# A change to a kernel

A Trainium2 kernel in raw Bass. Each change is traced through the code before it is run; then its result is given, and at the end why.

## The inputs

From the reference program:

~~~python
kernel_name = 'mk_gnn_resnorm_d4_gnn_r8_a44f54'
~~~

The reference program's inputs, by name, type and shape:

~~~text
x: float32 [6250, 128]
src: int32 [206250]
dst: int32 [206250]
edge_attr_64: float32 [206250, 64]
L0_gnn_W1: float32 [320, 128]
L0_gnn_b1: float32 [128]
L0_gnn_W2: float32 [128, 128]
L0_gnn_b2: float32 [128]
L0_gnn_U1: float32 [256, 128]
L0_gnn_c1: float32 [128]
L0_gnn_U2: float32 [128, 128]
L0_gnn_c2: float32 [128]
L0_gnn_gamma: float32 [128]
L0_gnn_beta: float32 [128]
L1_gnn_W: float32 [128, 128]
L1_gnn_att_src: float32 [4, 32]
L1_gnn_att_dst: float32 [4, 32]
L1_gnn_gat_bias: float32 [128]
L1_gnn_skip_W: float32 [128, 128]
L1_gnn_skip_b: float32 [128]
L1_gnn_ln_g: float32 [128]
L1_gnn_ln_b: float32 [128]
L2_gnn_W_src: float32 [128, 128]
L2_gnn_b_src: float32 [128]
L2_gnn_W_dst: float32 [128, 128]
L2_gnn_b_dst: float32 [128]
L2_gnn_W_val: float32 [128, 128]
L2_gnn_b_val: float32 [128]
L2_gnn_attn_l: float32 [4, 32]
L2_gnn_attn_r: float32 [4, 32]
L3_gnn_W: float32 [128, 128]
L3_gnn_att_src: float32 [8, 16]
L3_gnn_att_dst: float32 [8, 16]
L3_gnn_bias: float32 [128]
L3_gnn_gamma: float32 [128]
L3_gnn_beta: float32 [128]
~~~

## The kernel

This version passes the check below. Parts that the changes do not touch are left out, as marked.

~~~python
import concourse.bass as bass
from concourse import mybir
from contextlib import ExitStack
def gnn_program(nc, A, out):
    fp32 = mybir.dt.float32
    i32 = mybir.dt.int32
    ALU = mybir.AluOpType
    ACT = mybir.ActivationFunctionType
    AX = mybir.AxisListType
    P = 128
    N = out.shape[0]
    E = A["edge_attr_64"].shape[1]
    ED = A["edge_attr_64"].shape[0]
    K = A["src"].shape[2]
    CH = A["src"].shape[0]
    TILES = K * CH
    PAIRS = CH // 2
    PIECES = 4
    PIECE = TILES // PIECES
    WIN = 32
    BLK = 512
    NP = A["x"].shape[0]
    NBLK = NP // BLK
    Q = BLK // P
    GR = -(-K // 4)
    LAYERS = 4
    HEADS = [1, 4, 4, 8]
    HM = max(HEADS)
    BIG = float(2 ** 100)
# ... lines 30 to 32 left out
    def tiles_of(g):
        return min(4, K - 4 * g)
    ctx = ExitStack()
    with ctx:
        def sb(name, shape, dt=fp32):
            return ctx.enter_context(nc.sbuf_tensor(name, shape, dt))
        def sem(name):
            return ctx.enter_context(nc.semaphore(name))
        def pair(name):
            return [sem(f"{name}{b}") for b in range(2)]
        def dram(name, shape, dt=fp32):
            return nc.dram_tensor(name, shape, dt, kind="Internal").ap()
        width = [P] + [P + h for h in HEADS[1:]]
        rows = [dram(f"rows{l}", (NP, width[l])) for l in range(LAYERS)]
# ... lines 47 to 57 stand in the diff
        row_head = {h: sb(f"row_head{h}", [P, h]) for h in (4, 8)}
        row_tile = {h: sb(f"row_tile{h}", [P, K]) for h in (4, 8)}
# ... lines 60 to 65 stand in the diff
        join = sb("join", [HM, 2, 2, K])
        wtab = sb("wtab", [P, 2, K * P])
# ... lines 68 to 72 left out
        cdiag = sb("cdiag", [HM, HM * K])
        notfirst = sb("notfirst", [P, K])
# ... lines 75 to 91 stand in the diff
        mv = sb("mv", [P, Q, 2])
        rstd = sb("rstd", [P, Q])
        bnst = sb("bnst", [P, NBLK, 6])
# ... lines 95 to 97 left out
        w1e = sb("w1e", [ED, P])
# ... lines 99 to 117 left out
        skipb = sb("skipb", [P, 1])
# ... lines 119 to 130 stand in the diff
        step = sem("vector_setup_step")
        setup_pe = sem("setup_products_ready")
        setup_copied = sem("setup_products_copied")
        tables_in = sem("edge_tables_stored")
        gathered = [pair(f"gathered_l{l}_") for l in range(LAYERS)]
        win_loaded = [pair(f"windows_loaded_l{l}_") for l in range(LAYERS)]
        idx_loaded = pair("indices_loaded")
        ef_loaded = pair("edge_features_loaded")
        brk_loaded = pair("breaks_loaded")
        messages = pair("messages_ready")
# ... lines 141 to 146 stand in the diff
        pre_added = pair("preactivation_added")
        hidden = sem("hidden_ready")
# ... lines 149 to 153 left out
        dst_ready = pair("target_scores_ready")
        vec = sem("vector_score_step")
# ... lines 156 to 162 stand in the diff
        agg_in, agg_out, agg_copied = (sem(f"aggregate_{w}") for w in ("ready", "multiplied", "copied"))
# ... lines 164 to 169 stand in the diff
        new_ready, new_kept = sem("new_features_ready"), sem("new_features_kept")
        new_turned, new_copied = sem("new_features_turned"), sem("new_features_copied")
        tab_out, tab_ready, stored = sem("table_rows_multiplied"), sem("table_rows_ready"), sem("table_rows_stored")
# ... lines 173 to 175 left out
        N_BUILT = 10
        STEP_FIRST, STEP_ATT, STEP_TABLES, STEP_END = 1, 3, 13, 22
        VEC = 6
        def chunks(l, i, b):
# ... lines 180 to 185 stand in the diff
            return (l - 1) * PAIRS + i
        def blocks(layers, l, k):
            return NBLK * sum(m < l for m in layers) + k
# ... lines 189 to 193 left out
        def _(sp):
# ... lines 195 to 235 left out
            for l in range(LAYERS):
# ... lines 237 to 241 left out
                H = HEADS[l]
                with sp.Fori(0, PAIRS) as i:
                    for b in range(2):
                        t0 = (2 * i + b) * K
                        sp.wait_ge(gathered[l][b], 16 * K * i)
                        sp.dma_start(idx[:, b, :], A["src"][bass.ds(2 * i + b, 1), :, :]
# ... lines 248 to 254 stand in the diff
                            sp.wait_ge(messages[b], guses(l, i))
# ... lines 256 to 260 left out
                        _, first = nc.values_load_multi_w_load_instructions(
                            base_i[0:1, bass.ds(t0, K)], engines=(sp.engine,), min_val=0, max_val=N,
# ... lines 263 to 272 stand in the diff
                             rowsof(new)).then_inc(final, 16)
            sp.wait_ge(new_ready, blocks(MID, 3, NBLK))
# ... lines 275 to 279 left out
        def _(pool):
# ... lines 281 to 302 left out
            def node_norms(l, k):
                for j in range(NORMS[l]):
                    pool.wait_ge(var_ready, norms_before(l, k) + j + 1)
                    nc.gpsimd.tensor_tensor(rstd[:, :], varn[:, :], minus_half[:, :], ALU.pow).then_inc(rstd_ready, 1)
            for l in range(LAYERS):
                if l:
                    with pool.Fori(0, NBLK) as k:
                        node_norms(l - 1, k)
                with pool.Fori(0, PAIRS) as i:
                    for b in range(2):
                        pool.wait_ge(idx_loaded[b], 16 * (uses(l, i) + 1))
                        if l == 0:
                            pool.wait_ge(summed[b], uses(l, i))
                        else:
                            pool.wait_ge(messages[b], guses(l, i))
                            if l == 1:
                                pool.wait_ge(summed[b], PAIRS)
                        pool.wait_ge(stored, 32 * NBLK * (l + 1))
                        for t in range(K):
                            nc.gpsimd.indirect_dma_start(
                                G[:, b, t, 0:width[l]], None, rows[l],
                                bass.IndirectOffsetOnAxis(idx[:, b, t:t + 1], 0)).then_inc(gathered[l][b], 16)
# ... lines 325 to 329 left out
        def _(pe):
# ... lines 331 to 334 left out
            for k in range(4):
                nc.tensor.matmul(ps_mT[:, k * P:(k + 1) * P], ones[0:1, :], rowv[0:1, k, :], start=True, stop=True)
# ... lines 337 to 350 stand in the diff
                    last = nc.tensor.transpose(dst[:, q * P:(q + 1) * P], src[:, q * P:(q + 1) * P], ident[:, :])
                last.then_inc(signal, 1)
            def node_block(l, k):
                pe.wait_ge(x_in, blocks(ALL, l, k) + 1)
# ... lines 355 to 360 stand in the diff
                    nc.tensor.matmul(pn_a, rowv[0:1, RW["L0_gnn_b2"], :], f2[0:1, :], start=False,
# ... lines 362 to 377 left out
                if l < 3:
# ... lines 379 to 385 left out
                    for q in range(Q):
                        last = nc.tensor.matmul(pn_tab[:, q, 0:cw], xt[:, q * P:(q + 1) * P], w[:, :],
                                                start=True, stop=bias is None)
                        if bias is not None:
                            last = nc.tensor.matmul(pn_tab[:, q, 0:cw], ones[0:1, :], brow[0:1, bias, 0:cw],
# ... lines 391 to 393 left out
            def turn_membership(l, i, b):
                pe.wait_ge(memb_ready, chunks(l, i, b) + 1)
                pe.wait_ge(memb_copied, chunks(l, i, b))
                for g in range(GR):
                    n = tiles_of(g) * WIN
# ... lines 399 to 405 stand in the diff
                pe.wait_ge(win_loaded[l][b], 16 * K * (i + 1))
# ... lines 407 to 430 stand in the diff
                pe.wait_ge(sc_copied, g_ + 1)
                pe.wait_ge(run_ready, g_)
# ... lines 433 to 437 left out
                pe.wait_ge(seg_all, g_ + 1)
# ... lines 439 to 446 stand in the diff
                for g in range(GR):
                    n = tiles_of(g)
                    last = nc.tensor.matmul(ps_e[:, O_DST + 4 * g * H:O_DST + (4 * g + n) * H],
                                            membT[0:n * WIN, g * P:(g + 1) * P],
                                            wtab[0:n * WIN, b, g * BLK:g * BLK + n * H], start=True, stop=True)
                last.then_inc(dst_ready[b], 1)
# ... lines 453 to 483 stand in the diff
        def _(act):
            act.wait_ge(loaded, 16 * N_LOADS)
            act.wait_ge(setup_copied, 1)
            def copy(dst, src):
                return nc.scalar.activation(dst, src, ACT.Copy)
            def node_block(l, k):
                n = blocks((l,), l, k)
                xk = xn[:, bass.ds(k * Q, Q), :]
                if l == -1:
                    act.wait_ge(new_turned, k)
# ... lines 494 to 499 stand in the diff
                    copy(xt, pn_t).then_inc(old_copied, 1)
# ... lines 501 to 505 left out
                if l == 1:
                    act.wait_ge(self_diff, n + 1)
                    nc.scalar.activation(share[:, 4 * BLK:6 * BLK], share[:, 4 * BLK:6 * BLK],
                                         ACT.Exp).then_inc(self_exp, 1)
# ... lines 510 to 516 stand in the diff
                    copy(xt, pn_t).then_inc(new_copied, 1)
# ... lines 518 to 521 left out
                    cw = (w1 if l == -1 else wext[l + 1]).shape[1]
# ... lines 523 to 529 stand in the diff
                copy(membT[0:n, full:full + P], ps_mT[0:n, full:full + P]).then_inc(memb_copied, 1)
            def edge_mlp(l, i, b):
                c = chunks(l, i, b)
                copy_membership(l, i, b)
                for g in range(GR):
                    act.wait_ge(pre_added[g % 2], (GR // 2) * c + g // 2 + 1)
                    m = msg[:, b, 4 * g:4 * g + tiles_of(g), :]
                    nc.scalar.activation(m, m, ACT.Relu).then_inc(hidden, 1)
            def edge_attention(l, i, b):
                g_ = gchunks(l, i, b)
                H = HEADS[l]
                JH = K * H
                act.wait_ge(gathered[l][b], 16 * K * (i + 1))
                act.wait_ge(diff_ready, g_)
                copy(sflat[:, 0:JH].rearrange("p (h k) -> p h k", h=H),
                     G[:, b, :, P:P + H].rearrange("p k h -> p h k")).then_inc(sc_copied, 1)
                copy_membership(l, i, b)
                act.wait_ge(diff_ready, g_ + 1)
# ... lines 548 to 569 stand in the diff
        def _(dve):
            done = [0]
            def link(ins):
                done[0] += 1
                ins.then_inc(step, 1)
# ... lines 575 to 581 stand in the diff
            for k, (h, name) in enumerate(((4, "L1_gnn_att_src"), (4, "L1_gnn_att_dst"), (4, "L2_gnn_attn_l"),
# ... lines 583 to 585 left out
            for h in (4, 8):
                nc.vector.tensor_reduce(row_tile[h][:, :],
# ... lines 588 to 594 stand in the diff
            link(nc.vector.tensor_tensor(rel[:, :].rearrange("p (a n) -> p a n", a=PIECES),
# ... lines 596 to 614 left out
            link(nc.vector.tensor_scalar(single, single, 1.0, BIG, ALU.subtract, ALU.mult))
# ... lines 616 to 622 stand in the diff
                nc.vector.tensor_copy(wext[l][:, P:P + 2 * H].rearrange("p (a h) -> p a h", a=2),
                                      ps_e[:, k * HM:(k + 2) * HM].rearrange("p (a h) -> p a h", a=2)[:, :, 0:H])
# ... lines 625 to 630 stand in the diff
            nc.vector.tensor_copy(brow[0:1, 1, P:P + 8], ps_e[0:1, 64:72]).then_inc(setup_copied, 1)
            count = [0]
            def node_loop(l, steps, body):
                start = count[0]
                with dve.Fori(0, NBLK) as k:
                    count[0] = start + steps * k
                    made = [0]
                    def then(ins):
                        made[0] += 1
                        ins.then_inc(nvec, 1)
                        dve.wait_ge(nvec, start + steps * k + made[0])
                    body(l, k, then)
                    assert made[0] == steps, (l, made)
                count[0] = start + steps * NBLK
            norms = [0]
            def stretch(a):
                return a.unsqueeze(2).to_broadcast([P, Q, P])
            def layer_norm(then, src, dst):
                for q in range(Q):
                    o = nc.vector.bn_stats(stats[:, q, :], src[:, q, :])
                then(o)
                dve.wait_ge(built, N_BUILT)
                for q in range(Q):
                    o = nc.vector.bn_aggr(mv[:, q, :], stats[:, q, :])
                then(o)
                nc.vector.tensor_scalar(varn[:, :], mv[:, :, 1], EPS_LN, None, ALU.add).then_inc(var_ready, 1)
# ... lines 657 to 660 left out
            def node_block(l, k, then):
# ... lines 662 to 676 stand in the diff
                if l == 1:
# ... lines 678 to 699 left out
                if l == 2:
                    then(ts(f1, a_wgt, 1e-30, None, ALU.max))
                    then(nc.vector.reciprocal(f1, f1))
                    dve.wait_ge(feat_turned, m)
# ... lines 704 to 710 stand in the diff
                    then(layer_norm(then, src, t3))
# ... lines 712 to 723 left out
                    dve.wait_ge(final, 16 * k)
# ... lines 725 to 735 stand in the diff
                w = win_iota[:, :].unsqueeze(1).to_broadcast([P, K, WIN])
                nc.vector.tensor_tensor(memb[:, b, :].rearrange("p (k w) -> p k w", k=K), r, w,
                                        ALU.is_equal).then_inc(memb_ready, 1)
            def edge_mlp(l, i, b):
                c = chunks(l, i, b)
                make_membership(l, i, b)
                dve.wait_ge(gathered[l][b], 16 * K * (i + 1))
                for g in range(GR):
                    n = tiles_of(g)
                    dve.wait_ge(pre_ready[g % 2], (GR // 2) * c + g // 2 + 1)
                    nc.vector.tensor_tensor(msg[:, b, 4 * g:4 * g + n, :], G[:, b, 4 * g:4 * g + n, 0:P],
                                            ps_pre[g % 2][:, 0:n * P].rearrange("p (k f) -> p k f", k=n),
                                            ALU.add).then_inc(pre_added[g % 2], 1)
            def edge_attention(l, i, b):
                g_ = gchunks(l, i, b)
                H = HEADS[l]
                JH = K * H
                tt, ts, stt = nc.vector.tensor_tensor, nc.vector.tensor_scalar, nc.vector.scalar_tensor_tensor
                v0 = VEC * g_
                tiles = bass.ds((2 * i + b) * K, K)
                make_membership(l, i, b)
                ts(notfirst[:, :], rel[:, tiles], 0.0, -BIG, ALU.not_equal, ALU.mult).then_inc(vec, 1)
                dve.wait_ge(brk_loaded[b], 16 * sum((HEADS[m] + 1) * PAIRS for m in range(1, l))
                            + 16 * (H + 1) * (i + 1))
                dve.wait_ge(sc_turned, g_ + 1)
                dve.wait_ge(seg_turned, g_)
                nc.vector.tensor_tensor_scan(segm[0:JH, :], brk[0:JH, b, :], ps_t[0:JH, 0:P], -BIG,
                                             ALU.add, ALU.max).then_inc(seg_fwd, 1)
                dve.wait_ge(seg_fwd, g_ + 1)
                dve.wait_ge(last_ready, g_)
                ts(lastm[0:JH, 0:H], row_head[H][0:JH, :], segm[0:JH, P - 1:P], None,
                   ALU.mult).then_inc(last_masked, 1)
                body = segm[0:JH, 0:P - 1][:, ::-1]
                nc.vector.tensor_tensor_scan(body, brk[0:JH, b, 1:P][:, ::-1], body, segm[0:JH, P - 1:P],
                                             ALU.add, ALU.max).then_inc(seg_all, 1)
            def edge_scores(l, i, b):
                g_ = gchunks(l, i, b)
                H = HEADS[l]
# ... lines 774 to 791 left out
                dst = ps_e[:, O_DST:O_DST + JH].rearrange("p (k h) -> p h k", h=H)
# ... lines 793 to 798 left out
                tt(s[2], s[1], ps_e[:, O_SEG:O_SEG + JH], ALU.max).then_inc(vec, 1)
# ... lines 800 to 807 stand in the diff
                dve.wait_ge(vec, v0 + 5)
# ... lines 809 to 814 left out
            def edge_messages(l, i, b):
                g_ = gchunks(l, i, b)
# ... lines 817 to 833 stand in the diff
                if l:
                    dve.wait_ge(fac_ready, gchunks(l, i, b) + 1)
# ... lines 836 to 865 stand in the diff
                    nc.vector.memset(wtab[:, :, :], 0.0).then_inc(wtab_clear, 1)
                if l:
# ... lines 868 to 884 stand in the diff
            left = N - (NBLK - 1) * BLK
            nth = [start]
            def then(ins):
# ... lines 888 to 894 stand in the diff
            then(nc.vector.tensor_tensor(bnsc[:, 0:1], bnsc[:, 0:1], col("L3_gnn_gamma"), ALU.mult))
# ... lines 896 to 906 left out
    P, K = 128, 13
# ... lines 908 to 910 left out
    chunks = -(-edges // (P * K))
# ... lines 912 to 919 left out
    dst = _lay(a["dst"], pad, n)
# ... lines 921 to 933 left out
~~~

## The check

Each version is built for the chip and then run in the instruction-level simulator with its race detector on. The run must end, and the outputs must be finite and agree with the reference within bounds. A version can fail by a data race, a semaphore race, a deadlock, NaN or inf, wrong values, a read of memory that it has not written, or a refusal by the build. The simulator fills memory that was never written with NaN and refuses most reads of bytes that still belong to an earlier tile.

## Change 1, to the kernel above

~~~diff
--- before.py
+++ after.py
@@ -47,11 +47,14 @@
         wins = [dram(f"wins{l}", (NP, P if l == 0 else HEADS[l])) for l in range(LAYERS)]
         breaks = dram("breaks", (TILES, P))
         joins = dram("joins", (2, TILES))
-        acc = sb("acc", [P, 3, NP])
+        acc = sb("acc", [P, NP])
+        hacc = sb("hacc", [WIN + HM, NP])
         xn = sb("xn", [P, NP // P, P])
         base_i = sb("base_i", [P, TILES], i32)
         rel = sb("rel", [P, TILES])
         ident = sb("ident", [P, P])
+        spread = sb("spread", [HM, 2, P])
+        masks = {4: sb("masks4", [P, 2, 4]), 8: sb("masks8", [P, 2, 8])}
         ones = sb("ones", [P, P])
         win_iota = sb("win_iota", [P, WIN])
         head_of = {4: sb("head4", [P, 4]), 8: sb("head8", [P, 8])}
@@ -60,6 +63,7 @@
         G = sb("G", [P, 2, K, ROW])
         idx = sb("idx", [P, 2, K], i32)
         msg = sb("msg", [P, 2, K, P])
+        prob = sb("prob", [P, 2, K * HM])
         memb = sb("memb", [P, 2, K * WIN])
         membT = sb("membT", [P, GR * P])
         brk = sb("brk", [P, 2, P])
@@ -75,17 +79,16 @@
         scores = sb("scores", [P, 3, K * HM])
         diff = sb("diff", [P, 2, K * HM])
         prow = sb("prow", [1, K * HM])
-        maxf = sb("maxf", [P, K * HM])
-        facm = sb("facm", [P, K * HM])
-        fac = sb("fac", [P, 2, K])
-        share = sb("share", [P, max(12 * BLK, 4 * TILES, 3 * K * P)])
-        ef = share[0:ED, 0:2 * K * P].rearrange("p (b n) -> p b n", b=2)
-        prob = share[:, 0:2 * K * P].rearrange("p (b n) -> p b n", b=2)
-        maxe = share[:, 2 * K * P:3 * K * P]
+        maxf = sb("maxf", [P, 2, K * HM])
+        facm = sb("facm", [P, 2, K * HM])
+        fac = sb("fac", [P, 2, 2, K])
+        share = sb("share", [P, max(12 * BLK, 4 * TILES)])
+        lhs = share[0:ED + WIN, 0:2 * K * P].rearrange("p (b n) -> p b n", b=2)
         xt, f1, f2, f3, f4, f5, feat, old, tmp, new = (share[:, k * BLK:(k + 1) * BLK] for k in range(10))
         tab = share[:, 10 * BLK:12 * BLK].rearrange("p (q n) -> p q n", q=Q)
         def rowsof(a):
             return a.rearrange("p (q f) -> p q f", q=Q)
+        hst = sb("hst", [HM, 2, BLK])
         minus_half = sb("minus_half", [P, Q])
         varn = sb("varn", [P, Q])
         stats = sb("stats", [P, Q, 6])
@@ -119,12 +122,13 @@
         def col(name):
             return cols[:, COL[name]:COL[name] + 1]
         ps = ctx.enter_context(nc.psum_tensor("ps", [P, 8, BLK], fp32))
-        ps_acc = [ps[:, 0:2, :], ps[:, 2:4, :]]
+        ps_msg, ps_wgt = [ps[:, 0, :], ps[:, 2, :]], [ps[:, 1, :], ps[:, 3, :]]
         ps_mT, ps_e, ps_t, ps_max = (ps[:, k, :] for k in (4, 5, 6, 7))
         ps_pre = [ps[:, 6, :], ps[:, 7, :]]
         O_DST, O_CAR, O_FAC, O_SEG = (k * K * HM for k in range(4))
         ps_last = ps[:, 6, 2 * P:2 * P + K]
         pn_tab = ps[:, 0:2, :].rearrange("p a n -> p (a n)").rearrange("p (q n) -> p q n", q=Q)
+        pn_max = ps[:, 0, :]
         pn_a, pn_b, pn_c, pn_d, pn_n, pn_t = (ps[:, k, :] for k in range(2, 8))
         loaded = sem("inputs_loaded")
         built = sem("constants_built")
@@ -141,6 +145,7 @@
         memb_ready, memb_turned, memb_copied = (sem(f"membership_{w}") for w in ("ready", "turned", "copied"))
         summed = pair("window_sums_ready")
         added = pair("window_sums_added")
+        weighed = pair("window_weights_added")
         wtab_clear = sem("window_blocks_cleared")
         maxed = sem("window_maxima_kept")
         pre_ready = pair("preactivation_ready")
@@ -156,7 +161,7 @@
         diff_ready = sem("score_differences_ready")
         factor_ready, prob_ready = sem("carry_factors_ready"), sem("weights_ready")
         fac_spread, fac_masked, fac_ready = (sem(f"carry_factors_{w}") for w in ("spread", "masked", "by_feature"))
-        brkT_ready, maxf_ready, maxe_ready = sem("first_flags_turned"), sem("first_maxima_ready"), sem("maxima_widened")
+        brkT_ready, maxf_ready = sem("first_flags_turned"), sem("first_maxima_ready")
         nvec = sem("node_vector_step")
         x_in = sem("node_rows_copied")
         old_turned, old_copied = sem("old_features_turned"), sem("old_features_copied")
@@ -164,6 +169,8 @@
         hid_out, hid_ready, upd_out = sem("update_hidden_multiplied"), sem("update_hidden_ready"), sem("update_multiplied")
         self_out, self_diff, self_exp = (sem(f"self_loop_{w}") for w in ("products_ready", "differences_ready", "weights_ready"))
         var_ready, rstd_ready = sem("variances_ready"), sem("inverse_deviations_ready")
+        wide_out = sem("head_sums_spread")
+        bn_in, bn_wide, bn_done = sem("batch_head_sums_copied"), sem("batch_head_sums_spread"), sem("batch_block_ready")
         bn_var, bn_rstd = sem("batch_variance_ready"), sem("batch_inverse_deviation_ready")
         bn_ready = sem("batch_statistics_ready")
         feat_ready, feat_turned = sem("layer_output_ready"), sem("layer_output_turned")
@@ -180,6 +187,8 @@
             return l * CH + 2 * i + b
         def gchunks(l, i, b):
             return (l - 1) * CH + 2 * i + b
+        def is_last(i, b):
+            return isinstance(i, int) and i == PAIRS - 1 and b == 1
         def uses(l, i):
             return l * PAIRS + i
         def guses(l, i):
@@ -248,7 +257,7 @@
                                      .rearrange("o p k -> p (o k)")).then_inc(idx_loaded[b], 16)
                         if l == 0:
                             sp.wait_ge(summed[b], uses(l, i))
-                            sp.dma_start(ef[:, b, :], A["edge_attr_64"][:, bass.ds(t0 * P, K * P)]).then_inc(
+                            sp.dma_start(lhs[0:ED, b, :], A["edge_attr_64"][:, bass.ds(t0 * P, K * P)]).then_inc(
                                 ef_loaded[b], 16)
                         else:
                             sp.wait_ge(dst_ready[b], guses(l, i))
@@ -263,10 +272,11 @@
                             skip_runtime_bounds_check_because="targets are node numbers")
                         for t in range(K):
                             g, q = t // 4, t % 4
-                            w = P if l == 0 else H
-                            o = g * BLK + q * w
-                            sp.dma_start(wtab[WIN * q:WIN * (q + 1), b, o:o + w],
-                                         wins[l][bass.ds(first[t], WIN), :]).then_inc(win_loaded[l][b], 16)
+                            if l == 0:
+                                dst = wtab[ED:ED + WIN, b, t * P:(t + 1) * P]
+                            else:
+                                dst = wtab[WIN * q:WIN * (q + 1), b, g * BLK + q * H:g * BLK + (q + 1) * H]
+                            sp.dma_start(dst, wins[l][bass.ds(first[t], WIN), :]).then_inc(win_loaded[l][b], 16)
             with sp.Fori(0, NBLK - 1) as k:
                 sp.wait_ge(new_ready, blocks(MID, 3, k) + 1)
                 sp.dma_start(out[bass.ds(k * BLK, BLK), :].rearrange("(q p) c -> p q c", p=P),
@@ -337,14 +347,17 @@
             pe.wait_ge(step, STEP_FIRST)
             for k in range(PIECES):
                 last = nc.tensor.matmul(ps[:, k, 0:PIECE], ones[0:1, :],
-                                        acc[0:1, 0, k * PIECE:(k + 1) * PIECE], start=True, stop=True)
+                                        acc[0:1, k * PIECE:(k + 1) * PIECE], start=True, stop=True)
             last.then_inc(setup_pe, 1)
             pe.wait_ge(step, STEP_ATT)
             for k, (w, h) in enumerate(((0, 4), (0, 4), (1, 4), (2, 4), (3, 8), (3, 8))):
                 nc.tensor.matmul(ps_e[:, k * HM:k * HM + h], wT[:, w, :], att[:, k, 0:h], start=True, stop=True)
             nc.tensor.matmul(ps_e[0:1, 64:68], col("L2_gnn_b_src"), att[:, 2, 0:4], start=True, stop=True)
             nc.tensor.matmul(ps_e[0:1, 68:72], col("L2_gnn_b_dst"), att[:, 3, 0:4],
-                             start=True, stop=True).then_inc(setup_pe, 1)
+                             start=True, stop=True)
+            for k, h in enumerate((4, 8)):
+                last = nc.tensor.transpose(ps[0:h, 6 + k, 0:P], head_of[h][:, :], ident[:, :])
+            last.then_inc(setup_pe, 1)
             pe.wait_ge(setup_copied, 1)
             def turn(dst, src, signal):
                 for q in range(Q):
@@ -355,6 +368,13 @@
                 if l in SOME:
                     turn(pn_t, old, old_turned)
                 n = blocks((l,), l, k)
+                if l in (0, 1, 2):
+                    H = HEADS[l]
+                    sp_ = ones[0:1, :] if l == 0 else spread[0:H, 0, :]
+                    last = nc.tensor.matmul(pn_n, sp_, hst[0:H, 0, :], start=True, stop=True)
+                    if l == 1:
+                        last = nc.tensor.matmul(pn_max, sp_, hst[0:H, 1, :], start=True, stop=True)
+                    last.then_inc(wide_out, 1)
                 if l == 0:
                     pe.wait_ge(agg_in, n + 1)
                     nc.tensor.matmul(pn_a, w2[:, :], f1, start=True, stop=False)
@@ -399,7 +419,7 @@
                     last = nc.tensor.transpose(ps_mT[0:n, g * P:(g + 1) * P],
                                                memb[:, b, g * P:g * P + n], ident[:, :])
                 last.then_inc(memb_turned, 1)
-            def edge_mlp(l, i, b):
+            def front_mlp(l, i, b):
                 c = chunks(l, i, b)
                 turn_membership(l, i, b)
                 pe.wait_ge(ef_loaded[b], 16 * (i + 1))
@@ -407,24 +427,24 @@
                 pe.wait_ge(memb_copied, c + 1)
                 for g in range(GR):
                     pe.wait_ge(pre_added[g % 2], (GR // 2) * c + g // 2)
-                    n = tiles_of(g)
-                    nc.tensor.matmul(ps_pre[g % 2][:, 0:n * P], membT[0:n * WIN, g * P:(g + 1) * P],
-                                     wtab[0:n * WIN, b, g * BLK:g * BLK + n * P], start=True, stop=False)
-                    for q in range(n):
-                        t = 4 * g + q
-                        last = nc.tensor.matmul(ps_pre[g % 2][:, q * P:(q + 1) * P], ef[:, b, t * P:(t + 1) * P],
-                                                w1e[:, :], start=False, stop=q == n - 1)
+                    for q in range(tiles_of(g)):
+                        t = slice((4 * g + q) * P, (4 * g + q + 1) * P)
+                        last = nc.tensor.matmul(ps_pre[g % 2][:, q * P:(q + 1) * P], lhs[:, b, t],
+                                                wtab[0:ED + WIN, b, t], start=True, stop=True)
                     last.then_inc(pre_ready[g % 2], 1)
+            def sums_mlp(l, i, b):
+                c = chunks(l, i, b)
                 pe.wait_ge(added[b], K * uses(l, i))
+                pe.wait_ge(weighed[b], K * uses(l, i))
                 for t in range(K):
                     if t % 4 == 0:
                         pe.wait_ge(hidden, GR * c + t // 4 + 1)
                     m = memb[:, b, t * WIN:(t + 1) * WIN]
                     o = slice(t * WIN, (t + 1) * WIN)
-                    nc.tensor.matmul(ps_acc[b][:, 0, o], msg[:, b, t, :], m, start=True, stop=True)
-                    last = nc.tensor.matmul(ps_acc[b][:, 1, o], ones[:, :], m, start=True, stop=True)
+                    nc.tensor.matmul(ps_msg[b][:, o], msg[:, b, t, :], m, start=True, stop=True)
+                    last = nc.tensor.matmul(ps_wgt[b][0:1, o], ones[:, 0:1], m, start=True, stop=True)
                 last.then_inc(summed[b], 1)
-            def edge_attention(l, i, b):
+            def front_attention(l, i, b):
                 g_ = gchunks(l, i, b)
                 H = HEADS[l]
                 JH = K * H
@@ -439,8 +459,6 @@
                 pe.wait_ge(fac_masked, g_)
                 nc.tensor.transpose(ps_e[:, O_SEG:O_SEG + P], segm[:, :], ident[:, :]).then_inc(seg_turned, 1)
                 if l == 1:
-                    pe.wait_ge(brk_loaded[b], 16 * (H + 1) * (i + 1))
-                    pe.wait_ge(maxed, K * (2 * i + b))
                     nc.tensor.transpose(ps_max[:, 0:P], brk[:, b, :], ident[:, :]).then_inc(brkT_ready, 1)
                 pe.wait_ge(memb_copied, chunks(l, i, b) + 1)
                 pe.wait_ge(win_loaded[l][b], 16 * K * (i + 1))
@@ -453,31 +471,59 @@
                 pe.wait_ge(cdiag_ready, g_ + 1)
                 nc.tensor.matmul(ps_e[:, O_CAR:O_CAR + JH], ones[0:H, :], cdiag[0:H, 0:JH],
                                  start=True, stop=True).then_inc(carry_spread, 1)
+            def spread_factors(l, i, b):
+                g_ = gchunks(l, i, b)
+                JH = K * HEADS[l]
                 pe.wait_ge(factor_ready, g_ + 1)
                 nc.tensor.matmul(ps_e[:, O_FAC:O_FAC + JH], ones[0:1, :], prow[0:1, 0:JH],
                                  start=True, stop=True).then_inc(fac_spread, 1)
+            def sums_attention(l, i, b):
+                H = HEADS[l]
                 pe.wait_ge(added[b], K * uses(l, i))
+                pe.wait_ge(weighed[b], K * uses(l, i))
                 pe.wait_ge(messages[b], guses(l, i) + 1)
                 if l == 1:
-                    pe.wait_ge(maxe_ready, 2 * i + b + 1)
+                    pe.wait_ge(maxf_ready, 2 * i + b + (1 if is_last(i, b) else 2))
                 for t in range(K):
                     m = memb[:, b, t * WIN:(t + 1) * WIN]
                     o = slice(t * WIN, (t + 1) * WIN)
-                    f = slice(t * P, (t + 1) * P)
-                    nc.tensor.matmul(ps_acc[b][:, 0, o], msg[:, b, t, :], m, start=True, stop=True)
-                    last = nc.tensor.matmul(ps_acc[b][:, 1, o], prob[:, b, f], m, start=True, stop=True)
+                    heads = slice(t, t + (H - 1) * K + 1, K)
+                    nc.tensor.matmul(ps_msg[b][:, o], msg[:, b, t, :], m, start=True, stop=True)
+                    last = nc.tensor.matmul(ps_wgt[b][0:H, o], prob[:, b, heads], m, start=True, stop=True)
                     if l == 1:
-                        last = nc.tensor.matmul(ps_max[:, o], maxe[:, f], m, start=True, stop=True)
+                        last = nc.tensor.matmul(ps_max[0:H, o], maxf[:, b, heads], m, start=True, stop=True)
                 last.then_inc(summed[b], 1)
+            def front(l, i, b):
+                (front_attention if l else front_mlp)(l, i, b)
+            def sums(l, i, b):
+                (sums_attention if l else sums_mlp)(l, i, b)
+            def factors(l, i, b):
+                if l:
+                    spread_factors(l, i, b)
             for l in range(LAYERS):
                 with pe.Fori(0, NBLK) as k:
                     node_block(l - 1, k)
-                with pe.Fori(0, PAIRS) as i:
-                    for b in range(2):
-                        (edge_mlp if l == 0 else edge_attention)(l, i, b)
+                front(l, 0, 0)
+                with pe.Fori(0, PAIRS - 1) as i:
+                    factors(l, i, 0)
+                    front(l, i, 1)
+                    sums(l, i, 0)
+                    factors(l, i, 1)
+                    front(l, i + 1, 0)
+                    sums(l, i, 1)
+                factors(l, PAIRS - 1, 0)
+                front(l, PAIRS - 1, 1)
+                sums(l, PAIRS - 1, 0)
+                factors(l, PAIRS - 1, 1)
+                sums(l, PAIRS - 1, 1)
                 pe.wait_ge(added[1], K * uses(l + 1, 0))
+                pe.wait_ge(weighed[1], K * uses(l + 1, 0))
                 if l == 1:
                     pe.wait_ge(maxed, K * CH)
+            with pe.Fori(0, NBLK) as k:
+                pe.wait_ge(bn_in, k + 1)
+                nc.tensor.matmul(pn_n, spread[0:HM, 1, :], hst[:, 0, :], start=True, stop=True).then_inc(bn_wide, 1)
+            pe.wait_ge(bn_ready, 1)
             with pe.Fori(0, NBLK) as k:
                 node_block(3, k)
         @block.scalar
@@ -494,6 +540,10 @@
                     copy(rowsof(new), xk).then_inc(x_in, 1)
                 else:
                     act.wait_ge(new_ready, blocks(MID, l, k))
+                    if l < 3:
+                        for c in range(2 if l == 1 else 1):
+                            copy(hst[0:HEADS[l], c, :],
+                                 hacc[c * WIN:c * WIN + HEADS[l], bass.ds(k * BLK, BLK)])
                     copy(rowsof(old), xk).then_inc(x_in, 1)
                 if l in SOME:
                     act.wait_ge(old_turned, blocks(SOME, l, k) + 1)
@@ -510,7 +560,7 @@
                 if l == 3:
                     act.wait_ge(bn_ready, 1)
                     act.wait_ge(feat_turned, blocks(MID, l, k))
-                    nc.scalar.activation(feat, acc[:, 0, bass.ds(k * BLK, BLK)], ACT.Relu,
+                    nc.scalar.activation(feat, acc[:, bass.ds(k * BLK, BLK)], ACT.Relu,
                                          bias=bnsc[:, 1:2], scale=bnsc[:, 0:1]).then_inc(feat_ready, 1)
                 if l < 3:
                     act.wait_ge(new_turned, blocks(MORE, l, k) + 1)
@@ -523,7 +573,15 @@
                     copy(tab[:, :, 0:cw], pn_tab[:, :, 0:cw]).then_inc(tab_ready, 1)
             def copy_membership(l, i, b):
                 act.wait_ge(memb_turned, chunks(l, i, b) + 1)
-                act.wait_ge(summed[1 - b], uses(l, i) + b)
+                if l == 0:
+                    act.wait_ge(pre_ready[1], (GR // 2) * chunks(l, i, b))
+                    for t in range(K):
+                        q = t % 4
+                        last = copy(lhs[ED:ED + WIN, b, t * P:(t + 1) * P],
+                                    ps_mT[q * WIN:(q + 1) * WIN, (t // 4) * P:(t // 4 + 1) * P])
+                    last.then_inc(memb_copied, 1)
+                    return
+                act.wait_ge(dst_ready[1 - b], guses(l, i) + b)
                 full = (K // 4) * P
                 copy(membT[:, 0:full], ps_mT[:, 0:full])
                 n = tiles_of(GR - 1) * WIN
@@ -548,22 +606,22 @@
                 act.wait_ge(fac_spread, g_)
                 nc.scalar.activation(prow[0:1, 0:JH], diff[0:1, 1, 0:JH], ACT.Exp).then_inc(factor_ready, 1)
                 act.wait_ge(summed[b], uses(l, i))
-                d = diff[:, 0, 0:JH].rearrange("p (h k) -> p k h", h=H)
-                nc.scalar.activation(prob[:, b, :].rearrange("p (k h c) -> p k h c", k=K, h=H),
-                                     d.unsqueeze(3).to_broadcast([P, K, H, P // H]), ACT.Exp).then_inc(prob_ready, 1)
-                if l == 1:
-                    act.wait_ge(maxf_ready, 2 * i + b + 1)
-                    m = maxf[:, 0:JH].rearrange("p (h k) -> p k h", h=H)
-                    copy(maxe.rearrange("p (k h c) -> p k h c", k=K, h=H),
-                         m.unsqueeze(3).to_broadcast([P, K, H, P // H])).then_inc(maxe_ready, 1)
+                nc.scalar.activation(prob[:, b, 0:JH], diff[:, 0, 0:JH], ACT.Exp).then_inc(prob_ready, 1)
             for l in range(LAYERS):
                 act.wait_ge(added[1], K * uses(l, 0))
+                act.wait_ge(weighed[1], K * uses(l, 0))
+                if l == 2:
+                    act.wait_ge(maxed, K * CH)
                 with act.Fori(0, NBLK) as k:
                     node_block(l - 1, k)
                 with act.Fori(0, PAIRS) as i:
                     for b in range(2):
                         (edge_mlp if l == 0 else edge_attention)(l, i, b)
             act.wait_ge(added[1], K * uses(LAYERS, 0))
+            act.wait_ge(weighed[1], K * uses(LAYERS, 0))
+            with act.Fori(0, NBLK) as k:
+                act.wait_ge(bn_wide, k)
+                copy(hst[:, 0, :], hacc[0:HM, bass.ds(k * BLK, BLK)]).then_inc(bn_in, 1)
             with act.Fori(0, NBLK) as k:
                 node_block(3, k)
         @block.vector
@@ -575,7 +633,7 @@
                 dve.wait_ge(step, done[0])
             dve.wait_ge(loaded, 16 * N_LOADS)
             dve.wait_ge(built, N_BUILT)
-            first = acc[0:1, 0, 0:TILES]
+            first = acc[0:1, 0:TILES]
             link(nc.vector.tensor_copy(first, base_i[0:1, :]))
             assert done[0] == STEP_FIRST
             nc.vector.tensor_copy(rel[:, :], base_i[:, :])
@@ -588,7 +646,12 @@
                                         ident[:, 0:K * h].rearrange("p (h k) -> p k h", h=h), AX.X, ALU.add)
             nc.vector.tensor_tensor(skipb[:, :], col("L1_gnn_gat_bias"), col("L1_gnn_skip_b"), ALU.add)
             nc.vector.memset(brow[:, :, :], 0.0)
-            link(nc.vector.memset(wtab[:, :, :], 0.0))
+            nc.vector.tensor_copy(wtab[0:ED, :, :].rearrange("p b (k n) -> p (b k) n", k=K),
+                                  w1e[:, :].unsqueeze(1).to_broadcast([ED, 2 * K, P]))
+            for h in (4, 8):
+                nc.vector.tensor_copy(masks[h][:, 0, :], head_of[h][:, :])
+                nc.vector.tensor_copy(masks[h][:, 1, :], ident[:, 0:h])
+            link(nc.vector.memset(hacc[:, :], 0.0))
             dve.wait_ge(setup_pe, 1)
             nc.vector.tensor_copy(wT[:, :, :].rearrange("p a n -> p (a n)"), ps_t)
             nc.vector.tensor_copy(bc[:, :, :].rearrange("p a n -> p (a n)"), ps_mT)
@@ -616,7 +679,7 @@
             link(nc.vector.tensor_scalar(cont, cont, 1.0, BIG, ALU.subtract, ALU.mult))
             link(nc.vector.memset(notfirst[:, :], 0.0))
             assert done[0] == STEP_TABLES, done
-            link(nc.vector.memset(acc[:, :, :], 0.0))
+            link(nc.vector.memset(acc[:, :], 0.0))
             dve.wait_ge(setup_pe, 2)
             for l, k in ((1, 0), (2, 2), (3, 4)):
                 H = HEADS[l]
@@ -625,6 +688,8 @@
             nc.vector.tensor_copy(wexp[:, :, :].rearrange("p a (h c) -> p a h c", h=4),
                                   ps_e[:, 0:2 * HM].rearrange("p (a h) -> p a h", a=2)[:, :, 0:4]
                                   .unsqueeze(3).to_broadcast([P, 2, 4, P // 4]))
+            for k, h in enumerate((4, 8)):
+                nc.vector.tensor_copy(spread[0:h, k, :], ps[0:h, 6 + k, 0:P])
             nc.vector.tensor_copy(brow[0:1, 0, P:2 * P], rowv[0:1, RW["L0_gnn_b1"], :])
             nc.vector.tensor_copy(brow[0:1, 1, 0:P], rowv[0:1, RW["L2_gnn_b_val"], :])
             dve.wait_ge(tables_in, 48)
@@ -662,15 +727,17 @@
                 tt, ts, stt = nc.vector.tensor_tensor, nc.vector.tensor_scalar, nc.vector.scalar_tensor_tensor
                 norms[0] = norms_before(l, k)
                 d = bass.ds(k * BLK, BLK)
-                a_sum, a_wgt, a_max = (acc[:, c, d] for c in range(3))
+                a_sum, a_wgt, a_max = acc[:, d], pn_n, pn_max
                 n = blocks((l,), l, k)
                 m = blocks(MID, l, k)
+                if l < 3:
+                    dve.wait_ge(wide_out, blocks((0, 1, 2), l, k) + 1)
                 if l == 0:
                     then(ts(f5, a_wgt, 1.0, None, ALU.max))
                     then(nc.vector.reciprocal(f5, f5))
                     dve.wait_ge(agg_out, n)
                     then(tt(f1, a_sum, f5, ALU.mult))
-                    ts(f2[0:1, :], acc[0:1, 1, d], 1.0, None, ALU.min).then_inc(agg_in, 1)
+                    ts(f2[0:1, :], a_wgt[0:1, :], 1.0, None, ALU.min).then_inc(agg_in, 1)
                     dve.wait_ge(upd_out, n + 1)
                     dve.wait_ge(feat_turned, m)
                     stt(feat, pn_c, col("L0_gnn_c2"), xt, ALU.add, ALU.add).then_inc(feat_ready, 1)
@@ -704,7 +771,8 @@
                     tt(feat, a_sum, f1, ALU.mult).then_inc(feat_ready, 1)
                 dve.wait_ge(feat_turned, m + 1)
                 if l < 3:
-                    ts(acc[:, 0:2, d], acc[:, 0:2, d], 0.0, None, ALU.mult)
+                    ts(acc[:, d], acc[:, d], 0.0, None, ALU.mult)
+                    ts(hacc[0:HM, d], hacc[0:HM, d], 0.0, None, ALU.mult)
                 src, t3 = rowsof(pn_n), rowsof(tmp)
                 dve.wait_ge(x_in, blocks(ALL, l, k) + 1)
                 if l in SOME:
@@ -725,11 +793,12 @@
                 layer_norm(then, t3, rowsof(new)).then_inc(new_ready, 1)
             def batch_sums(l, k, then):
                 d = bass.ds(k * BLK, BLK)
-                then(nc.vector.tensor_scalar(f1, acc[:, 1, d], 1e-16, 1e-30, ALU.add, ALU.max))
+                dve.wait_ge(bn_wide, k + 1)
+                then(nc.vector.tensor_scalar(f1, pn_n, 1e-16, 1e-30, ALU.add, ALU.max))
                 then(nc.vector.reciprocal(f1, f1))
-                then(nc.vector.tensor_tensor(f1, acc[:, 0, d], f1, ALU.mult))
-                then(nc.vector.tensor_scalar(acc[:, 0, d], f1, col("L3_gnn_bias"), None, ALU.add))
-                then(nc.vector.bn_stats(bnst[:, bass.ds(k, 1), :].rearrange("p o s -> p (o s)"), acc[:, 0, d]))
+                then(nc.vector.tensor_tensor(f1, acc[:, d], f1, ALU.mult))
+                then(nc.vector.tensor_scalar(acc[:, d], f1, col("L3_gnn_bias"), None, ALU.add))
+                then(nc.vector.bn_stats(bnst[:, bass.ds(k, 1), :].rearrange("p o s -> p (o s)"), acc[:, d]))
             def make_membership(l, i, b):
                 dve.wait_ge(summed[b], uses(l, i))
                 r = rel[:, bass.ds((2 * i + b) * K, K)].unsqueeze(2).to_broadcast([P, K, WIN])
@@ -800,8 +869,7 @@
                 dve.wait_ge(vec, v0 + 4)
                 if l == 1:
                     dve.wait_ge(brkT_ready, 2 * i + b + 1)
-                    dve.wait_ge(maxe_ready, 2 * i + b)
-                    stt(maxf[:, 0:JH], ps_max[:, 0:JH], -1.0 / BIG, s[2], ALU.mult, ALU.mult).then_inc(maxf_ready, 1)
+                    stt(maxf[:, b, 0:JH], ps_max[:, 0:JH], -1.0 / BIG, s[2], ALU.mult, ALU.mult).then_inc(maxf_ready, 1)
                     dve.wait_ge(maxf_ready, 2 * i + b + 1)
                 s12 = scores[:, 1:3, 0:JH].rearrange("p a (h k) -> p a h k", h=H)
                 tt(s12, s12, dst.unsqueeze(1).to_broadcast([P, 2, H, K]), ALU.add).then_inc(vec, 1)
@@ -817,17 +885,24 @@
                 H = HEADS[l]
                 JH = K * H
                 dve.wait_ge(prob_ready, g_ + 1)
-                nc.vector.tensor_tensor(msg[:, b, :, :], G[:, b, :, 0:P],
-                                        prob[:, b, :].rearrange("p (k f) -> p k f", k=K),
+                nc.vector.tensor_tensor(msg[:, b, :, :].rearrange("p k (h c) -> p k h c", h=H),
+                                        G[:, b, :, 0:P].rearrange("p k (h c) -> p k h c", h=H),
+                                        prob[:, b, 0:JH].rearrange("p (h k) -> p k h", h=H).unsqueeze(3)
+                                        .to_broadcast([P, K, H, P // H]),
                                         ALU.mult).then_inc(messages[b], 1)
+            def edge_factors(l, i, b):
+                g_ = gchunks(l, i, b)
+                H = HEADS[l]
+                JH = K * H
                 dve.wait_ge(fac_spread, g_ + 1)
-                fm = facm[:, 0:JH].rearrange("p (h k) -> p h k", h=H)
                 dve.wait_ge(fac_ready, g_)
-                nc.vector.tensor_tensor(fm, ps_e[:, O_FAC:O_FAC + JH].rearrange("p (h k) -> p h k", h=H),
-                                        head_of[H][:, :].unsqueeze(2).to_broadcast([P, H, K]),
+                nc.vector.tensor_tensor(facm[:, :, 0:JH].rearrange("p a (h k) -> p a h k", h=H),
+                                        ps_e[:, O_FAC:O_FAC + JH].rearrange("p (h k) -> p h k", h=H)
+                                        .unsqueeze(1).to_broadcast([P, 2, H, K]),
+                                        masks[H][:, :, :].unsqueeze(3).to_broadcast([P, 2, H, K]),
                                         ALU.mult).then_inc(fac_masked, 1)
                 dve.wait_ge(fac_masked, g_ + 1)
-                nc.vector.tensor_reduce(fac[:, b, :], facm[:, 0:JH].rearrange("p (h k) -> p k h", h=H),
+                nc.vector.tensor_reduce(fac[:, b, :, :], facm[:, :, 0:JH].rearrange("p a (h k) -> p a k h", h=H),
                                         AX.X, ALU.add).then_inc(fac_ready, 1)
             def add_sums(l, i, b):
                 dve.wait_ge(summed[b], uses(l, i) + 1)
@@ -836,30 +911,41 @@
                 _, first = nc.values_load_multi_w_load_instructions(
                     base_i[0:1, bass.ds((2 * i + b) * K, K)], engines=(dve.engine,), min_val=0, max_val=N,
                     skip_runtime_bounds_check_because="targets are node numbers")
+                H = HEADS[l]
                 for t in range(K):
-                    if t:
-                        dve.wait_ge(added[b], K * uses(l, i) + t)
+                    def after(done):
+                        if t:
+                            dve.wait_ge(done[b], K * uses(l, i) + t)
+                        else:
+                            dve.wait_ge(done[1 - b], K * (uses(l, i) + b))
+                    w = slice(t * WIN, (t + 1) * WIN)
+                    d = bass.ds(first[t], WIN)
+                    node, wgt = acc[:, d], hacc[0:H, d]
+                    after(added)
+                    if l == 0:
+                        nc.vector.tensor_tensor(node, node, ps_msg[b][:, w], ALU.add).then_inc(added[b], 1)
                     else:
-                        dve.wait_ge(added[1 - b], K * (uses(l, i) + b))
-                    w = slice(t * WIN, (t + 1) * WIN)
-                    node = acc[:, 0:2, bass.ds(first[t], WIN)]
+                        nc.vector.scalar_tensor_tensor(node, node, fac[:, b, 0, t:t + 1], ps_msg[b][:, w],
+                                                       ALU.mult, ALU.add).then_inc(added[b], 1)
+                    after(weighed)
                     if l == 0:
-                        nc.vector.tensor_tensor(node, node, ps_acc[b][:, :, w], ALU.add).then_inc(added[b], 1)
+                        nc.vector.tensor_tensor(wgt, wgt, ps_wgt[b][0:H, w], ALU.add).then_inc(weighed[b], 1)
                     else:
-                        nc.vector.scalar_tensor_tensor(node, node, fac[:, b, t:t + 1], ps_acc[b][:, :, w],
-                                                       ALU.mult, ALU.add).then_inc(added[b], 1)
+                        nc.vector.scalar_tensor_tensor(wgt, wgt, fac[0:H, b, 1, t:t + 1], ps_wgt[b][0:H, w],
+                                                       ALU.mult, ALU.add).then_inc(weighed[b], 1)
                     if l == 1:
                         dve.wait_ge(maxed, K * (2 * i + b) + t)
-                        nc.vector.tensor_copy(acc[:, 2, bass.ds(first[t], WIN)], ps_max[:, w]).then_inc(maxed, 1)
+                        nc.vector.tensor_copy(hacc[WIN:WIN + H, d], ps_max[0:H, w]).then_inc(maxed, 1)
             def front(l, i, b):
                 if l == 0:
                     edge_mlp(l, i, b)
                 else:
                     edge_attention(l, i, b)
-            def back(l, i, b):
-                if l:
                     edge_scores(l, i, b)
                     edge_messages(l, i, b)
+            def factors(l, i, b):
+                if l:
+                    edge_factors(l, i, b)
             STEPS = {0: 13, 1: 19, 2: 6, 3: 5}
             for l in range(LAYERS):
                 if l in (1, 3):
@@ -868,17 +954,17 @@
                     node_loop(l - 1, STEPS[l - 1], node_block)
                     nc.vector.memset(runmax[:, :], -BIG).then_inc(run_kept, 1)
                 front(l, 0, 0)
-                back(l, 0, 0)
                 with dve.Fori(0, PAIRS - 1) as i:
+                    factors(l, i, 0)
                     front(l, i, 1)
                     add_sums(l, i, 0)
-                    back(l, i, 1)
+                    factors(l, i, 1)
                     front(l, i + 1, 0)
                     add_sums(l, i, 1)
-                    back(l, i + 1, 0)
+                factors(l, PAIRS - 1, 0)
                 front(l, PAIRS - 1, 1)
                 add_sums(l, PAIRS - 1, 0)
-                back(l, PAIRS - 1, 1)
+                factors(l, PAIRS - 1, 1)
                 add_sums(l, PAIRS - 1, 1)
             node_loop(3, 5, batch_sums)
             start = count[0]
@@ -888,7 +974,7 @@
                 nth[0] += 1
                 ins.then_inc(nvec, 1)
                 dve.wait_ge(nvec, nth[0])
-            then(nc.vector.bn_stats(bnst[:, NBLK - 1, :], acc[:, 0, (NBLK - 1) * BLK:N]))
+            then(nc.vector.bn_stats(bnst[:, NBLK - 1, :], acc[:, (NBLK - 1) * BLK:N]))
             then(nc.vector.bn_aggr(bnmv[:, :], bnst[:, :, :].rearrange("p k s -> p (k s)")))
             nc.vector.tensor_scalar(bnsc[:, 0:1], bnmv[:, 1:2], EPS_LN, None, ALU.add).then_inc(bn_var, 1)
             dve.wait_ge(bn_rstd, 1)
~~~

### Trace

1. The diff, hunk by hunk:
 - Buffers: `acc` shrinks to `[P, NP]`. `hacc [40, NP]`, `spread`, `masks`, a separate `prob [P, 2, 104]` and `hst` appear. `maxf`, `facm` and `fac` gain an axis. `lhs` takes rows 0:96 of `share`.
 - PSUM: `ps_msg` takes banks 0 and 2, `ps_wgt` banks 1 and 3, `pn_max` bank 0. `pn_n` (bank 6) also carries widened head sums.
 - Semaphores: `weighed`, `wide_out`, `bn_in`, `bn_wide`, `bn_done` added; `maxe_ready` removed.
 - SP: edge features go to `lhs[0:64]`. Layer 0 windows go to `wtab[64:96]`.
 - PE: setup transposes, spreading matmuls, 96-row layer 0 product, `front`/`factors`/`sums` split, and a batch-norm loop.
 - ACT: `hst` copies, membership into `lhs`, narrow `prob`, and a batch-norm copy loop.
 - DVE: setup writes, `a_wgt = pn_n`, a new `edge_messages` operand, `edge_factors`, split `add_sums`, new loop order.

2. Layer 0 product. `lhs[:, b, t]` is 96 by 128 and `wtab[0:ED + WIN, b, t]` is 96 by 128. Rows 0:64 of `wtab` come from the setup copy of `w1e`, rows 64:96 from the window DMA. Rows 0:64 of `lhs` come from the edge-feature DMA, rows 64:96 from the ACT copies. PE waits on `ef_loaded`, `win_loaded` and `memb_copied` before reading. The ACT partition starts are 0, 32, 64 and 96 for reads and 64 for the write. This closes.

3. Is `wtab` block-diagonal for layer 1 although layer 0 left `w1e` there? `nc.vector.memset(wtab[:, :, :], 0.0).then_inc(wtab_clear, 1)` remains under `if l in (1, 3)`. SP's wait for it is among the left-out lines and is not altered by the diff.

4. Setup transposes write banks 6 and 7 after `pe.wait_ge(step, STEP_ATT)`. DVE's read of `ps_t` (bank 6) stands before the third `link`, the `rel` subtraction. The copies into `spread` follow `dve.wait_ge(setup_pe, 2)`, which the last transpose raises. This closes.

5. Bank 7 in layer 1: `pe.wait_ge(maxed, K * (2 * i + b))` was removed before the `brk` transpose. Take chunk 2. PE has waited for `seg_all` of chunk 2, which DVE raises in `front(l, 1, 0)`, after `add_sums(l, 0, 0)`. The maxima of chunk 0 are therefore copied. The removed `brk_loaded` wait is covered by the same `seg_all`, since DVE waited on the load before its scan. For the sums of chunk 0, `maxf_ready` must reach 2, so DVE has read chunk 1's transpose. In the last chunk `is_last` gives CH, which is the total. This closes.

6. Count of `membT`: for `b = 0`, `dst_ready[1]` must reach `guses(l, i)`, the previous chunk. For `b = 1`, `dst_ready[0]` must reach one more. PE order is factors(0), front(1), sums(0), factors(1), front(2), sums(1). DVE order is factors(0), front(1), add_sums(0), factors(1), front(2), add_sums(1). Chunk 2's membership waits `summed[0] >= 1`, raised by PE's sums(0), which stands before PE's front(2). No cycle appears.

7. Node block: ACT copies `hst`, raises `x_in`, PE spreads into `pn_n`, DVE waits `wide_out`. The next `hst` write follows `act.wait_ge(new_ready, ...)`, so both PE's read and DVE's use of bank 6 are over. `pn_max` in bank 0 meets `pn_tab`, whose ACT copy stands before the next `x_in`. This closes for the printed lines.

8. `edge_messages`, layer 1, with real shapes. H = 4, K = 13, P // H = 32, JH = 52. Output `msg[:, b, :, :].rearrange("p k (h c) -> p k h c", h=H)` is [128, 13, 4, 32]. The `G` operand has the same shape. The third is
 `prob[:, b, 0:JH].rearrange("p (h k) -> p h k", h=H).unsqueeze(3)`, shape [128, 4, 13, 1],
 followed by `.to_broadcast([P, K, H, P // H])`, target [128, 13, 4, 32].
 Can this be legal? A broadcast stretches dimensions of size 1. Here axis 1 would go from 4 to 13 and axis 2 from 13 to 4, and neither is 1. The removed code used `"p (h k) -> p k h"` with the same target, which gives [128, 13, 4, 1] and matches. The layout of `prob` really is (h k), as ACT writes `prob[:, b, 0:JH]` from `diff[:, 0, 0:JH]`, so only the output order of the rearrange is wrong. Layer 3 has H = 8 against K = 13 and mismatches too. Had the builder merely replaced the counts, the largest index would be 12*13 + 3 = 159. In slot b = 1 that is 104 + 159 = 263, past the 208 elements of a `prob` row. No reading yields the intended operand.

9. `edge_factors`: `facm` viewed as [128, 2, H, 13], the PSUM operand unsqueezed at axis 1 and broadcast to [P, 2, H, K], and the masks [128, 2, H, 1] to the same. All stretched axes are 1. The reduction over h gives [128, 2, 13], matching `fac[:, b, :, :]`. Mask 1 is `ident[:, 0:h]`, so partition h holds head h's factor. This closes.

10. The weight matmul: `heads = slice(t, t + (H - 1) * K + 1, K)` picks t, t+13, t+26, t+39 for H = 4, which gives H columns. The output `ps_wgt[b][0:H, o]` fits, as 416 columns are below 512.

11. Batch-norm loop. PE, trip k: `pe.wait_ge(bn_in, k + 1)`, then a matmul into `pn_n`. ACT, trip k: `act.wait_ge(bn_wide, k)`, then the copy with `bn_in`. DVE, trip k: `dve.wait_ge(bn_wide, k + 1)`, then reads `pn_n`. Does anything hold PE's trip 1 until DVE's trip 0 read is over? After the first matmul `bn_wide` is 1, ACT copies and raises `bn_in` to 2, and PE writes bank 6 again. Neither PE nor ACT waits on DVE there. `bn_done` is created, yet no changed line raises or waits for it. This is a data race, and the Trainium skill's PSUM page says such a write against a read in one bank and quadrant raises a collision rather than stalling. DVE's wait is a lower bound, so it gives no protection.

12. Ranking. The shape mismatch of step 8 is met when the instruction is constructed, before any simulation, on every schedule. The race of step 11 would be met only if the kernel were built, late in the run. The forecast is a refusal by the build at the `prob` broadcast in `edge_messages`. The data race in the batch-norm loop is second, should the broadcast be tolerated.

Verdict before the run: the build refuses it (chance of passing: 2 in 100).

### Result

The version failed with a data race.

~~~text
PsumBankConflict: PSUM bank conflict (core 0): DVE READ(ps) and the earlier PE WRITE(ps) both use PSUM bank 7, partitions 0-31, and nothing orders them: the earlier instruction is PE instruction #12338 and engine DVE is only synchronized with PE instructions through #12328.
Prior Instruction I-2313 :  PE Matmult out=[dt.float32@ps_set+3648:[[4096, 4], [1, 32]]] in=[dt.float32@memb_set+480:[[832, 128], [1, 32]], dt.float32@maxf_set+106:[[208, 128], [13, 4]]] start_tensor_calc=True stop_tensor_calc=True tile_size=(128, 32) tile_position=(0, 0) 
Current Instruction I-5219 : DVE TensorCopy out=[dt.float32@hacc_set:R[DVE_tmp_5224][[6656, 4], [1, 32]]] in=[dt.float32@ps_set+3584:[[4096, 4], [1, 32]]]  update:S[window_maxima_kept]++1
~~~

## Trying a fix

PE's matmul writes `ps_max` at 3584 + 64, from `memb` 416 + 64 and `maxf` 104 + 2: tile 2, slot 1. DVE copies tile 0's maxima. `summed[0]` covers #12328; one factor product and nine sum products reach #12338. So this is the tail: sums of chunk CH-1 against copies of chunk CH-2. `is_last` asks `maxf_ready` only for CH, raised in DVE's last `front`, before `add_sums(l, PAIRS - 1, 0)`. Dropping the `maxed` wait before the `brk` transpose exposed this. The repair needs K times the chunk number in `maxed` before each chunk's sums; `sums_attention` is the place, since the tail's `front` runs too early. Step 11's batch loop has the same slip: PE rewrites `pn_n` unheld by DVE, and `bn_done` can hold it.

~~~diff
--- before.py
+++ after.py
@@ -485,4 +485,5 @@
                 if l == 1:
                     pe.wait_ge(maxf_ready, 2 * i + b + (1 if is_last(i, b) else 2))
+                    pe.wait_ge(maxed, K * (2 * i + b))
                 for t in range(K):
                     m = memb[:, b, t * WIN:(t + 1) * WIN]
@@ -523,4 +524,5 @@
             with pe.Fori(0, NBLK) as k:
                 pe.wait_ge(bn_in, k + 1)
+                pe.wait_ge(bn_done, k)
                 nc.tensor.matmul(pn_n, spread[0:HM, 1, :], hst[:, 0, :], start=True, stop=True).then_inc(bn_wide, 1)
             pe.wait_ge(bn_ready, 1)
@@ -795,5 +797,6 @@
                 d = bass.ds(k * BLK, BLK)
                 dve.wait_ge(bn_wide, k + 1)
-                then(nc.vector.tensor_scalar(f1, pn_n, 1e-16, 1e-30, ALU.add, ALU.max))
+                nc.vector.tensor_scalar(f1, pn_n, 1e-16, 1e-30, ALU.add, ALU.max).then_inc(bn_done, 1)
+                dve.wait_ge(bn_done, k + 1)
                 then(nc.vector.reciprocal(f1, f1))
                 then(nc.vector.tensor_tensor(f1, acc[:, d], f1, ALU.mult))
@@ -967,5 +970,5 @@
                 factors(l, PAIRS - 1, 1)
                 add_sums(l, PAIRS - 1, 1)
-            node_loop(3, 5, batch_sums)
+            node_loop(3, 4, batch_sums)
             start = count[0]
             left = N - (NBLK - 1) * BLK
~~~

The new wait orders the last maxima sums behind the previous chunk's copies. No cycle forms: those copies need only `summed[0]`, already raised by PE. `bn_done` holds each later PE write to bank 6 until DVE has read it. DVE's first batch instruction now counts there, so four `nvec` steps remain and the assertion holds. Layers 2 and 3, not yet reached, may hide another fault, as may unprinted lines. Chance of passing: 82 in 100.

The patched version passed the check.

The run confirms that the check passes; the patched version was not run on a chip. The new wait cures the fault. "before each chunk's sums" overstates the need: earlier chunks were already ordered by `maxf_ready`. "need only `summed[0]`" is false: `add_sums` also waits for `fac_ready` and `added[1]`, both reached without PE's last sums. The `bn_done` hunk gives up only the unordered overlap on `pn_n`; no run tested it alone.

## Why change 1 failed

The rule is the message's, and the Trainium skill's PSUM page agrees: an unordered PE write and VectorE read of one bank and quadrant collide. Before the change, PE ran each chunk's `front` and sums together, and `pe.wait_ge(maxed, K * (2 * i + b))` before the `brk` transpose protected both writes of bank 7. A chip would be exposed to that error, and to wrong maxima (not run).

The trace in hindsight. Step 5 went wrong. It closed with "In the last chunk `is_last` gives CH, which is the total", and never asked which DVE work precedes the increment to CH. Step 6 had printed the order only for a middle trip; writing out the tail of both engines shows the gap.

The forecast drawn in step 12 from step 8, a refusal by the build at the `prob` broadcast, is refuted: the build produced a program, and the patched version passed with that operand untouched.

Step 11 found a different hazard, in the batch-norm loop, which the first run did not reach. By the code it is real: nothing held PE's next write of `pn_n` behind DVE's read. The patched version adds `pe.wait_ge(bn_done, k)` and raises `bn_done` on the instruction that reads `pn_n`; no run showed that race by itself.

To carry over. When a wait on one buffer stands in for another through the order of a software-pipelined loop, and a special case lowers its count for the last trip, write out both engines' epilogue and check that the increment still follows the last read of the shared PSUM bank.
